# A change to a kernel

A Trainium2 kernel in raw Bass. Each change is traced through the code before it is run; then its result is given, and at the end why.

## The inputs

From the reference program:

~~~python
kernel_name = 'mk_conv_preact_d1_conv_nchw256_r2_0708f7'
_drawn_inputs = setup_inputs
def setup_inputs(seed: int=0):
    np.random.seed(seed)
    _w = jnp.asarray
    def _rec_inputs():
        import jax
        import jax.numpy as jnp
        _gk = jax.random.key(seed)
        x = 7.22e-05 + 1 * jax.random.normal(jax.random.fold_in(_gk, 1), (32, 128, 32, 32), jnp.float32)
        return x
    x = _rec_inputs()
    def _L0_conv_setup():
        import jax, jax.numpy as jnp
        import numpy as np
        EPS = 1e-05
        def _bn(x, gamma, beta, axes, ch_shape):
            mean = jnp.mean(x, axis=axes, keepdims=True)
            var = jnp.var(x, axis=axes, keepdims=True)
            xn = (x - mean) * jax.lax.rsqrt(var + EPS)
            return xn * gamma.reshape(ch_shape) + beta.reshape(ch_shape)
        key = jax.random.key(seed)
        ks = jax.random.split(key, 5)
        b, d, n1, n2 = (32, 128, 32, 32)
        k_dim, h, v = (16, 4, 32)
        n = n1 * n2
        m = n
        std_kv = 1.0 / np.sqrt(d)
        std_q = 1.0 / np.sqrt(d * k_dim)
        return {'x': jax.random.normal(ks[0], (b, d, n1, n2), jnp.float32), 'Wq': jax.random.normal(ks[1], (k_dim * h, d), jnp.float32) * std_q, 'Wk': jax.random.normal(ks[2], (k_dim, d), jnp.float32) * std_kv, 'Wv': jax.random.normal(ks[3], (v, d), jnp.float32) * std_kv, 'E': jax.random.normal(ks[4], (n, m, k_dim), jnp.float32), 'gamma_v': jnp.ones((m,), jnp.float32), 'beta_v': jnp.zeros((m,), jnp.float32), 'gamma_q': jnp.ones((k_dim,), jnp.float32), 'beta_q': jnp.zeros((k_dim,), jnp.float32)}
    _L0_conv_all = _L0_conv_setup()
    _L0_conv_in = {k: v for k, v in _L0_conv_all.items() if k in ('Wq', 'Wk', 'Wv', 'E', 'gamma_v', 'beta_v', 'gamma_q', 'beta_q')}
    del _L0_conv_all
    return {'x': x, 'L0_conv_Wq': _L0_conv_in['Wq'], 'L0_conv_Wk': _L0_conv_in['Wk'], 'L0_conv_Wv': _L0_conv_in['Wv'], 'L0_conv_E': _L0_conv_in['E'], 'L0_conv_gamma_v': _L0_conv_in['gamma_v'], 'L0_conv_beta_v': _L0_conv_in['beta_v'], 'L0_conv_gamma_q': _L0_conv_in['gamma_q'], 'L0_conv_beta_q': _L0_conv_in['beta_q']}
def setup_inputs(seed=0):
    import zlib
    import numpy as np
    out = dict(_drawn_inputs(seed))
    spreads = {'L0_conv_gamma_v': (1.0, 0.2),
     'L0_conv_beta_v': (0.0, 0.1),
     'L0_conv_gamma_q': (1.0, 0.2),
     'L0_conv_beta_q': (0.0, 0.1)}
    factors = {'L0_conv_Wk': 8.0}
    for name, (base, spread) in spreads.items():
        noise = np.random.default_rng([zlib.crc32(name.encode()), seed]).standard_normal(out[name].shape)
        drawn = base * np.exp(spread * noise) if base else spread * noise
        out[name] = jnp.asarray(drawn.astype(out[name].dtype))
    for name, factor in factors.items():
        out[name] = (out[name] * factor).astype(out[name].dtype)
    return out
~~~

## The kernel

This version passes the check below. Parts that the changes do not touch are left out, as marked.

~~~python
import concourse.bass as bass
from concourse import mybir
from contextlib import ExitStack
def lambda_conv_kernel(nc: bass.Bass, x, Wq, Wk, Wv, E, gamma_v, beta_v, gamma_q, beta_q, out):
    f32 = mybir.dt.float32
    f32r = mybir.dt.float32r
    ALU = mybir.AluOpType
    ACT = mybir.ActivationFunctionType
    AX = mybir.AxisListType
    P = 128
    B, C, H, W = x.shape
    D = C
    J = H * W // D
    N = H * W
    KD = Wk.shape[0]
    NH = Wq.shape[0] // KD
    V = Wv.shape[0]
    A = P // V
    G = B // A
    BV = B * V
    BH = B * NH
    QC, KC = KD * NH, KD
    PC = QC + KC + V
    TN = P // KD
    TILES = N // TN
    PAIRS = TILES // 2
    HALF = P // 2
    BANK = 512
    MJ = J // 2
    BC = BV // 2
    NP = 7
    PLAIN = 3
    PPB = 4
    BLOCKS = PAIRS // PPB
    GROUPS = PAIRS // 2
    GN = 4 * TN
    QT = 4
    GB = 4
    SLOTS = 3 * GB
    MAIN = 2 * GB
    BATCHES = [(0, 1), (1, 1), (2, 2), (4, 2), (6, 2)] + [(b, GB) for b in range(2 * GB, B, GB)]
    ACT_NORMED, ACT_BATCHES = 4, 3
    QS = 3
    V_PARTS = (range(0, 2), range(2, J))
    GN_C = C // 32
    EPS = 1e-5
    ctx = ExitStack()
    def sb(name, shape, dt=f32, stack=ctx):
        return stack.enter_context(nc.sbuf_tensor(name, shape, dt))
    with ctx:
# ... lines 51 to 137 left out
        pos = sb("pos", [P, 2, 2, BV])
        ps_a = ctx.enter_context(nc.psum_tensor("ps_a", [P, 2, BV], f32))
        ps_b = ctx.enter_context(nc.psum_tensor("ps_b", [P, 2, BV], f32))
        q_dram = nc.dram_tensor("q_dram", (C, A, J * KD, G * NH), f32).ap()
        bank_a, bank_b, bank_c = ps_a[:, 0, 0:BANK], ps_a[:, 0, BANK:BV], ps_a[:, 1, 0:BANK]
        bank_d = ps_a[:, 1, BANK:BV]
# ... lines 144 to 147 left out
        V_HI_SLOT = [0, 2, 3, 1, 4, 6, 5]
        B12_HI_SLOT, B12_LO_SLOT = 1, 6
        FIRST_SLOTS = ((0, 1, 2, 3), (4, 5, 6, 0), (1, 2, 3, 4))
        def raw_block(t, half, col):
            return t[:, half * MJ:(half + 1) * MJ, col * BC:(col + 1) * BC]
        def value_raw(i):
            return (raw_block(v_nat, 0, 0), t_raw[:, 1], t_raw[:, 0], raw_block(v_nat, 0, 1),
                    raw_block(v_nat, 1, 0), t_raw[:, 2], raw_block(v_nat, 1, 1))[i]
        def value_lo(i):
            return (raw_block(b_lo, 0, 0), t_lo[:, 1], t_lo[:, 0], raw_block(b_lo, 0, 1),
                    raw_block(b_lo, 1, 0), t_lo[:, 2], raw_block(b_lo, 1, 1))[i]
        def value_hi(i):
            return v_hi[:, V_HI_SLOT[i]]
        def e_block(tile, half):
            return e_nat[:, tile * TN:(tile + 1) * TN, half * MJ * KD:(half + 1) * MJ * KD
                         ].rearrange("p n (j k) -> p j n k", j=MJ)
        def e_source(i):
            return (e_block(0, 0), s_buf[:, 1], s_buf[:, 0], e_block(1, 0),
                    e_block(0, 1), e_block(1, 1), e_block(0, 1))[i]
        def first_block(n):
            return e_block(n % 2, n // 2)
        BANK_OF = ((bank_a, bank_a, bank_b, bank_a, bank_c, bank_a, bank_b),
                   (bank_d, bank_a, bank_b, bank_a, bank_c, bank_a, bank_b))
        STARTS = ((True, False, True, False, True, False, False), (True, True, True, False, True, False, False))
        BANKS = ((bank_a, 0, 0), (bank_b, 0, 1), (bank_c, 1, 0), (bank_d, 1, 1))
        ACDB, DACB = (0, 2, 3, 1), (3, 0, 2, 1)
        FINISH = (ACDB, ACDB, DACB)
        STOPS = (False, False, False, False, True, True, True)
        def x_in(s):
            return x_main[:, s] if s < MAIN else x_more[:, s - MAIN]
        def slots(k):
            b, count = BATCHES[k]
            return slice(b % SLOTS, b % SLOTS + count)
        def sem(name):
            return ctx.enter_context(nc.semaphore(name))
# ... lines 183 to 242 left out
        product_done = sem("product_done")
        evacuated = sem("evacuated")
        q_blk_loaded = [sem(f"q_blk_loaded{i}") for i in range(2)]
        q_diag_ready = sem("q_diag_ready")
        queried = sem("queried")
        res_loaded = sem("res_loaded")
        res_added = sem("res_added")
        res_stored = sem("res_stored")
# ... lines 251 to 257 left out
        def _(sp):
            def load_x(b, i):
                sp.dma_start(x_in(i), x_v[:, bass.ds(b, 1), :]).then_inc(x_loaded[i], 16)
            def held(value):
                return value if isinstance(value, int) else sp.snap(value)
            def load_e(p, tile):
                n = held(p * (2 * TN) + tile * TN)
                sp.dma_start(e_nat[:, tile * TN:(tile + 1) * TN], e_v[:, bass.ds(n, TN), :]).then_inc(e_loaded[tile], 16)
            def next_e(p):
                sp.wait_ge(e_lo_ready, p * NP + NP - 1)
                load_e(p + 1, 1)
                sp.wait_ge(e_lo_ready, p * NP + NP)
                load_e(p + 1, 0)
            def load_q(m, buf):
                sp.dma_start(q_blk[:, buf * QT:(buf + 1) * QT, :].rearrange("p c (a f) -> p (c a) f", a=A),
                             q_dram_v[:, bass.ds(held(m * (QT * A)), QT * A), :]).then_inc(q_blk_loaded[buf], 16)
            def load_res(grp, half):
                at = held(grp * GN)
                for a in range(A):
                    sp.dma_start(res[a * V:(a + 1) * V, :, half, :],
                                 x_q[:, a * G * NH:(a + 1) * G * NH, bass.ds(at, GN)]).then_inc(res_loaded, 16)
            def store_res(grp, half, begin=0, end=GN, rows=range(G * NH)):
                at = held(grp * GN + begin)
                for a in range(A):
                    sp.dma_start(out_q[:, a * G * NH + rows.start:a * G * NH + rows.stop, bass.ds(at, end - begin)],
                                 res[a * V:(a + 1) * V, rows.start:rows.stop, half, begin:end]).then_inc(res_stored, 16)
            def store_q(a):
                sp.wait_ge(proj_read, 8 * a + 8)
                sp.dma_start(q_dram[:, a], q_nat[:, a % QS].rearrange("p j k g h -> p (j k) (g h)")
                             ).then_inc(q_stored[a % QS], 16)
# ... lines 288 to 318 left out
            next_e(2)
            sp.wait_ge(q_diag_ready, 2)
            load_q(2, 0)
            sp.wait_ge(res_added, 2)
            store_res(0, 0)
            def even_loads(p, grp, half):
                next_e(p)
                sp.wait_ge(res_added, p)
                store_res(grp - 1, 1 - half)
            def odd_loads(p, grp, half, queries=True):
                next_e(p)
                sp.wait_ge(res_stored, grp * (16 * A))
                load_res(grp + 1, 1 - half)
                if queries:
                    sp.wait_ge(q_diag_ready, p + 1)
                    load_q(grp + 2, half)
            odd_loads(3, 1, 1)
            sp.wait_ge(queried, PPB)
            with sp.Fori(1, BLOCKS - 1) as blk:
                for half in range(2):
                    even_loads(blk * PPB + 2 * half, blk * 2 + half, half)
                    odd_loads(blk * PPB + 2 * half + 1, blk * 2 + half, half)
            even_loads(PAIRS - 4, GROUPS - 2, 0)
            odd_loads(PAIRS - 3, GROUPS - 2, 0, queries=False)
            even_loads(PAIRS - 2, GROUPS - 1, 1)
            sp.wait_ge(res_added, PAIRS - 1)
            store_res(GROUPS - 1, 1, 0, 2 * TN)
            sp.wait_ge(res_added, PAIRS)
            store_res(GROUPS - 1, 1, 2 * TN, GN, range(0, G * NH // 2))
            sp.wait_ge(res_added, PAIRS + 1)
            store_res(GROUPS - 1, 1, 2 * TN, GN, range(G * NH // 2, G * NH))
            sp.wait_ge(res_stored, (GROUPS + 2) * 16 * A)
        @block.gpsimd
        def _(pool):
            steps = [0]
            def link(ins):
                steps[0] += 1
                ins.then_inc(pool_step, 1)
                pool.wait_ge(pool_step, steps[0])
            pool.memset(ident[:], 0.0).then_inc(memsets, 1)
            pool.memset(group_avg[:], 1.0 / (4 * GN_C)).then_inc(memsets, 1)
            pool.memset(row_mask[:], 1.0).then_inc(memsets, 1)
            pool.memset(ones[:], 1.0).then_inc(consts, 1)
            pool.memset(inv_p[:], 1.0 / (P * 2 * A)).then_inc(consts, 1)
            pool.memset(minus_half[:], -0.5).then_inc(consts, 1)
            pool.wait_ge(memsets, 3)
            pool.affine_select(out=ident[:], in_=ident[:], compare_op=ALU.not_equal, fill=1.0, base=0,
# ... lines 366 to 378 left out
            def norm_images(k):
# ... lines 380 to 390 left out
                for i in range(sl.start, sl.stop):
                    xi = x_in(i)
                    pool.tensor_scalar(xi, xi, gn_rstd[:, i:i + 1], gn_bias[:, i:i + 1],
                                       ALU.mult, ALU.add).then_inc(x_normed, 1)
            def shift_keys(a):
                pool.wait_ge(key_spread_ready, a + 1)
                pool.tensor_tensor(keys[:, :, :, a], keys[:, :, :, a], key_spread[:].unsqueeze(1).to_broadcast([P, J, G, KD]),
                                   ALU.subtract).then_inc(keys_shifted, 1)
            def sum_keys(a):
                pool.wait_ge(keys_exp, a + 1)
                if a > 0:
                    pool.wait_ge(exp_summed, a)
                link(pool.tensor_tensor(level[:], keys[:, 0:4, :, a], keys[:, 4:8, :, a], ALU.add))
                link(pool.tensor_tensor(level[:, 0:2], level[:, 0:2], level[:, 2:4], ALU.add))
                of_a = exp_sum[:].rearrange("p (g a k) -> p g a k", a=A, k=KD)[:, :, a]
                pool.tensor_tensor(of_a, level[:, 0], level[:, 1], ALU.add).then_inc(exp_summed, 1)
            def values_rstd(part):
                js = slice(V_PARTS[part].start, V_PARTS[part].stop)
                pool.wait_ge(v_var_ready, part + 1)
                pool.tensor_tensor(v_rstd[:, js], v_var[:, js], minus_half[:, js], ALU.pow).then_inc(v_rstd_ready, 1)
            def first_lo(n):
                pool.wait_ge(e_hi_ready, n + 1 if n < 3 else NP)
                pool.tensor_tensor(e_lo[:, FIRST_SLOTS[0][n]], first_block(n), e_hi[:, FIRST_SLOTS[0][n]].bitcast(f32),
                                   ALU.subtract).then_inc(e_lo_ready, 1 if n < 3 else 4)
            def queries_rstd():
                pool.wait_ge(q_var_ready, 1)
                pool.tensor_tensor(q_tmp[:, 1:2], q_tmp[:, 0:1], minus_half[:, 0:1], ALU.pow).then_inc(q_rstd_ready, 1)
            def e_sums(p, first=False):
                pool.wait_ge(e_loaded[1], p * 16 + 16)
                if not first:
                    pool.wait_ge(e_lo_ready, p * NP - NP + 3)
                pool.tensor_tensor(s_buf[:, 0], e_block(1, 0), e_block(1, 1), ALU.add).then_inc(s_ready, 1)
                pool.wait_ge(s_ready, p * 4 - 4 * PLAIN + 1)
                pool.wait_ge(e_loaded[0], p * 16 + 16)
                pool.tensor_tensor(s_buf[:, 1], s_buf[:, 0], e_block(0, 0), ALU.subtract).then_inc(s_ready, 1)
                a21 = e_block(1, 0)
                pool.tensor_tensor(a21, e_block(0, 0), a21, ALU.subtract).then_inc(s_ready, 1)
            def e_last_sum(p):
                pool.wait_ge(e_lo_ready, p * NP + 5)
                pool.wait_ge(s_ready, p * 4 - 4 * PLAIN + 2)
                a12 = e_block(0, 1)
                pool.tensor_tensor(a12, a12, s_buf[:, 1], ALU.subtract).then_inc(s_ready, 1)
# ... lines 433 to 453 left out
            def pair(p):
                e_sums(p + 1)
                e_last_sum(p + 1)
# ... lines 457 to 465 left out
        def _(act):
            act.wait_ge(w_transposed, 1)
            nc.scalar.activation(w_cols[:], ps_a[:, 0, 0:PC], ACT.Copy).then_inc(w_ready, 1)
            def read_xt(b, i, first):
                act.wait_ge(x_transposed, b + 1)
                if not (first and i < 2):
                    act.wait_ge(projected, b - 1)
                nc.scalar.activation(x_t[:, i % 2], ps_a[:, i % 2], ACT.Copy).then_inc(xt_ready, 1)
            def read_proj(b, a, i, slot):
                act.wait_ge(projected, b + 1)
                pr = ps_b[:, i % 2].rearrange("p (j f) -> p j f", f=P)
                nc.scalar.activation(v_nat[:, :, i * P + a * V:i * P + (a + 1) * V],
                                     pr[:, :, QC + KC:PC], ACT.Copy).then_inc(values_read, 1)
                nc.scalar.activation(keys[:, :, i, a],
                                     pr[:, :, QC:QC + KC], ACT.Copy)
                nc.scalar.activation(q_nat[:, slot, :, :, i, :],
                                     pr[:, :, 0:QC].rearrange("p j (k h) -> p j k h", h=NH),
                                     ACT.Copy).then_inc(proj_read, 1)
            def exp_keys(a):
                act.wait_ge(keys_shifted, a + 1)
                nc.scalar.activation(keys[:, :, :, a], keys[:, :, :, a], ACT.Exp).then_inc(keys_exp, 1)
            def first_hi(p, n):
                if n < 2:
                    act.wait_ge(e_loaded[n], p * 16 + 16)
                if (p, n) in ((1, 3), (2, 0)):
                    act.wait_ge(half_done, 1)
                if (p, n) in ((2, 1), (2, 2)):
                    act.wait_ge(first_summed, 4)
                if (p, n) == (2, 3):
                    act.wait_ge(half_done, 2)
                ins = nc.scalar.activation(e_hi[:, FIRST_SLOTS[p][n]], first_block(n), ACT.Copy)
                ins.then_inc(e_hi_ready, 1 if n < 3 else 4)
# ... lines 498 to 512 left out
            def first_values_hi(c):
                nc.scalar.activation(v_hi[:, c, 0], v_nat[:, 0, c * BC:(c + 1) * BC], ACT.Identity, bias=v_shift[:, 0:1],
                                     scale=v_scale[:, 0:1]).then_inc(v_hi_first if c == 0 else v_hi_ready, 1)
            def values_hi(j):
                s = (0, 4)[j // MJ]
                nc.scalar.activation(v_hi[:, s:s + 2, j % MJ], v_nat[:, j].rearrange("p (c v) -> p c v", c=2), ACT.Identity,
                                     bias=v_shift[:, j:j + 1], scale=v_scale[:, j:j + 1]).then_inc(v_hi_ready, 1)
            def normalise(j):
                act.wait_ge(v_hi_ready, j + 1)
                nc.scalar.activation(v_nat[:, j], v_nat[:, j], ACT.Identity, bias=v_shift[:, j:j + 1],
                                     scale=v_scale[:, j:j + 1]).then_inc(v_normed_act, 1)
            def t_hi(i, n):
                act.wait_ge(t_ready, n)
                nc.scalar.activation(value_hi(i), value_raw(i), ACT.Copy).then_inc(t_hi_ready, 1)
            def norm_image(b, k):
                act.wait_ge(gn_biased, k + 1)
                xi = x_in(b)
                nc.scalar.activation(xi, xi, ACT.Identity, bias=gn_bias[:, b:b + 1], scale=gn_rstd[:, b:b + 1]
                                     ).then_inc(x_normed_act, 1)
# ... lines 532 to 576 left out
            def norm_queries(p, i, part):
                if part.start == 0:
                    if i % 2 == 0:
                        act.wait_ge(q_blk_loaded[i // 2], (p // PPB) * 16 + 16)
                    if i % 2 == 0 and not (isinstance(p, int) and p == 0):
                        act.wait_ge(queried, p)
                of = q_blk[:, (i % 4) * 2:(i % 4) * 2 + 2].rearrange("p t f -> p (t f)")
                to = q_diag[:, i % 2].rearrange("p t (f n) -> p n (t f)", n=TN)
                for n in part:
                    ins = nc.scalar.activation(to[:, n], of, ACT.Identity, bias=q_shift_n[:, n:n + 1], scale=q_scale_n[:, n:n + 1])
                if part.stop == TN:
                    ins.then_inc(q_diag_ready, 1)
            ALL = range(0, TN)
            PARTS = (range(0, 2), range(2, 4), range(4, 5), range(5, 6), range(6, 7), range(7, 8))
            def pair(p, i, last):
                split_hi(p, 6)
                if last:
                    norm_queries(p, i, ALL)
                else:
                    for n in range(NP - 1):
                        norm_queries(p, i, PARTS[n])
                        split_hi(p + 1, n)
# ... lines 599 to 623 left out
        def _(dve):
            steps = [0]
            def link(ins):
                steps[0] += 1
                ins.then_inc(dve_step, 1)
                dve.wait_ge(dve_step, steps[0])
# ... lines 630 to 649 left out
            def gn_finish(k):
                dve.wait_ge(gn_summed, k + 1)
                nc.vector.tensor_reduce(gn_out[:, slots(k)], gn_ps[:, 0:12 * BATCHES[k][1]].rearrange("p (b n s) -> p b s n", n=4, s=3),
                                        AX.X, ALU.add).then_inc(gn_read, 1)
            def value_stats(a, at, images=range(G), js=range(J)):
                dve.wait_ge(values_read, 8 * a + images.stop)
                for j in js:
                    of_a = v_nat[:, j].rearrange("p (g a v) -> p g a v", a=A, v=V)[:, images.start:images.stop, a]
                    ins = nc.vector.bn_stats(v_stats[:, j, at], of_a)
                return ins
            def some_query_stats(a, ks):
                dve.wait_ge(proj_read, 8 * a + 8)
                for k in ks:
                    ins = nc.vector.bn_stats(q_stats[:, k, a], q_nat[:, a % QS, :, k].rearrange("p j g h -> p j (g h)"))
                return ins
            def split_lo(p, i):
                dve.wait_ge(e_hi_ready, p * NP + i + 1)
                nc.vector.tensor_tensor(e_lo[:, i], e_source(i), e_hi[:, i].bitcast(f32),
                                        ALU.subtract).then_inc(e_lo_ready, 1)
            def first_lo(p, n):
                if (p, n) == (1, 0):
                    dve.wait_ge(e_lo_ready, NP)
                dve.wait_ge(e_hi_ready, p * NP + (n + 1 if n < 3 else NP))
                nc.vector.tensor_tensor(e_lo[:, FIRST_SLOTS[p][n]], first_block(n), e_hi[:, FIRST_SLOTS[p][n]].bitcast(f32),
                                        ALU.subtract).then_inc(e_lo_ready, 1 if n < 3 else 4)
            def value_split_lo(i):
                nc.vector.tensor_tensor(value_lo(i), value_raw(i), value_hi(i).bitcast(f32),
                                        ALU.subtract).then_inc(v_lo_ready, 1)
            def t_split_lo(i, n):
                dve.wait_ge(t_hi_ready, n)
                nc.vector.tensor_tensor(value_lo(i), value_raw(i), value_hi(i).bitcast(f32),
                                        ALU.subtract).then_inc(t_lo_ready, 1)
            def keys_max(a):
                dve.wait_ge(proj_read, 8 * a + 8)
                if a > 0:
                    dve.wait_ge(key_max_turned, a)
                link(nc.vector.tensor_tensor(top_level[:], keys[:, 0:4, :, a], keys[:, 4:8, :, a], ALU.max))
                link(nc.vector.tensor_tensor(top_level[:, 0:2], top_level[:, 0:2], top_level[:, 2:4], ALU.max))
                nc.vector.tensor_tensor(key_max[:], top_level[:, 0], top_level[:, 1], ALU.max).then_inc(key_max_ready, 1)
            def keys_top(a):
                dve.wait_ge(key_max_turned, a + 1)
                link(nc.vector.tensor_reduce(key_top[:], turned_ps, AX.X, ALU.max))
                if a > 0:
                    dve.wait_ge(key_top_spread, a)
                nc.vector.tensor_scalar(key_diag[:], ident[:], key_top[:], None, ALU.mult).then_inc(key_diag_ready, 1)
            def copy_key_top(a):
                dve.wait_ge(key_top_spread, a + 1)
                if a > 0:
                    dve.wait_ge(keys_shifted, a)
                nc.vector.tensor_copy(key_spread[:].rearrange("p g k -> p (g k)"), spread_ps).then_inc(key_spread_ready, 1)
            def group(a):
                value_stats(a, a)
                keys_max(a)
# ... lines 703 to 754 left out
            def evacuate_head(p, odd):
                dve.wait_ge(product_done, p * NP - PLAIN * NP + 1)
                ins = nc.vector.tensor_tensor(head[:], BANK_OF[odd][0], content[:, 0:BC], ALU.add)
                if odd:
                    for t in range(2):
                        ins = nc.vector.tensor_tensor(pos[:, odd, t, BC:BV], bank_d, content[:, BC:BV], ALU.add)
                ins.then_inc(evacuated, 1)
            def evacuate_a(p, n, to, plus):
                dve.wait_ge(product_done, p * NP - PLAIN * NP + n)
                nc.vector.tensor_tensor(to, bank_a, plus, ALU.add).then_inc(evacuated, 1)
            left, right = slice(0, BC), slice(BC, BV)
            def evacuate_u2(p, odd):
                if odd:
                    dve.wait_ge(evacuated, p * NP + 1)
                evacuate_a(p, 2, pos[:, odd, 0, right], pos[:, odd, 0, right] if odd else content[:, right])
            def evacuate_u3(p, odd):
                if odd:
                    dve.wait_ge(evacuated, p * NP + 1)
                evacuate_a(p, 4, pos[:, odd, 1, right], pos[:, odd, 1, right] if odd else content[:, right])
            def evacuate_c22(p, odd):
                dve.wait_ge(evacuated, p * NP + 3)
                nc.vector.tensor_tensor(pos[:, odd, 1, right], bank_b, pos[:, odd, 1, right], ALU.add).then_inc(evacuated, 1)
            def evacuate_c11(p, odd):
                dve.wait_ge(product_done, p * NP - PLAIN * NP + 5)
                dve.wait_ge(evacuated, p * NP + 1)
                nc.vector.tensor_tensor(pos[:, odd, 0, left], bank_c, head[:], ALU.add).then_inc(evacuated, 1)
            def evacuate_c21(p, odd):
                if odd:
                    dve.wait_ge(evacuated, p * NP + 1)
                evacuate_a(p, 6, pos[:, odd, 1, left], head[:] if odd else content[:, left])
            def evacuate_c12(p, odd):
                dve.wait_ge(product_done, p * NP - PLAIN * NP + 7)
                dve.wait_ge(evacuated, p * NP + 2)
                nc.vector.tensor_tensor(pos[:, odd, 0, right], bank_b, pos[:, odd, 0, right], ALU.add).then_inc(evacuated, 1)
            def evacuate_first(p):
                for n, (bank, t, col) in enumerate(BANKS[n] for n in FINISH[p]):
                    cols = (left, right)[col]
                    dve.wait_ge(first_summed, p * 4 + n + 1)
                    if n == 0 and p > 1:
                        dve.wait_ge(queried, p - 1)
                    nc.vector.tensor_tensor(pos[:, p % 2, t, cols], bank, content[:, cols], ALU.add
                                            ).then_inc(evacuated, 4 if n == 0 else 1)
            def add_out(p):
                if p % 2 == 0:
                    dve.wait_ge(res_loaded, max(p // 2 + 1, 2) * (16 * A))
                dve.wait_ge(queried, p + 1)
                r = res[:, :, (p // 2) % 2, (p % 2) * 2 * TN:(p % 2 + 1) * 2 * TN].rearrange("v f (t n) -> v f t n", t=2)
                s = ps_b[:, 0, 0:BANK].rearrange("v (t f n) -> v f t n", t=2, n=TN)
                nc.vector.tensor_tensor(r, s, r, ALU.add).then_inc(res_added, 1)
            def add_group(p, half):
                dve.wait_ge(res_loaded, p * (8 * A) + 16 * A)
                dve.wait_ge(queried, p + 2)
                r = res[:, :, half].rearrange("v f (t n) -> v f t n", t=4)
                s = ps_b[:, 0].rearrange("v (t f n) -> v f t n", t=4, n=TN)
                nc.vector.tensor_tensor(r, s, r, ALU.add).then_inc(res_added, 2)
            def add_half(p, half):
                dve.wait_ge(queried, p + 1 + half)
                rows = slice(half * G * NH // 2, (half + 1) * G * NH // 2)
                r = res[:, :, (p // 2) % 2, (p % 2) * 2 * TN:(p % 2 + 1) * 2 * TN].rearrange("v f (t n) -> v f t n", t=2)
                s = ps_b[:, 0, half * BANK:(half + 1) * BANK].rearrange("v (t f n) -> v f t n", t=2, n=TN)
                nc.vector.tensor_tensor(r[:, rows], s[:, rows], r[:, rows], ALU.add).then_inc(res_added, 1)
            def lam_scale():
                dve.wait_ge(lam_summed, 1)
                for a in range(A):
                    rows = slice(a * V, a * V + KD)
                    ins = nc.vector.reciprocal(inv_sum[rows], sum_ps[rows])
                link(ins)
                dve.wait_ge(lam_zeroed, 1)
                for a in range(A):
                    rows = slice(a * V, a * V + KD)
                    nc.vector.tensor_tensor(lam_diag[rows].rearrange("p (g a v) -> p a g v", a=A, v=V)[:, a],
                                            lam_ps[rows].rearrange("p (g v) -> p g v", v=V),
                                            inv_sum[rows].unsqueeze(2).to_broadcast([KD, G, V]), ALU.mult
                                            ).then_inc(lam_masked, G // A)
            def query_moments():
                dve.wait_ge(q_stats_done, A)
                sets = q_stats[:].rearrange("p k a (e s) -> p k (a e) s", s=3)
                link(nc.vector.tensor_tensor(sets[:, :, :, 0], sets[:, :, :, 1], sets[:, :, :, 1], ALU.mult))
                link(nc.vector.tensor_reduce(q_sum[:], sets.rearrange("p k n s -> p k s n"), AX.X, ALU.add))
                link(nc.vector.scalar_tensor_tensor(q_sq[:], q_sum[:, :, 2], 1.0 / (G * J * NH // 2), q_sum[:, :, 0], ALU.mult, ALU.add))
                nc.vector.tensor_copy(q_in[:, 0], q_sum[:, :, 1].unsqueeze(1).to_broadcast([P, TN, KD]))
                nc.vector.tensor_copy(q_in[:, 1], q_sq[:].unsqueeze(1).to_broadcast([P, TN, KD])).then_inc(q_moments, 1)
            def query_affine():
                dve.wait_ge(q_averaged, 1)
                link(nc.vector.tensor_copy(q_out[:], q_ps))
                link(nc.vector.tensor_tensor(q_tmp[:, 2:3], q_out[:, 0:1], q_out[:, 0:1], ALU.mult))
                link(nc.vector.tensor_tensor(q_tmp[:, 0:1], q_out[:, 1:2], q_tmp[:, 2:3], ALU.subtract))
                nc.vector.tensor_scalar(q_tmp[:, 0:1], q_tmp[:, 0:1], EPS, None, ALU.add).then_inc(q_var_ready, 1)
                dve.wait_ge(q_rstd_ready, 1)
                link(nc.vector.tensor_tensor(q_scale[:], q_tmp[:, 1:2], gam_q[:], ALU.mult))
                link(nc.vector.tensor_tensor(q_tmp[:, 3:4], q_out[:, 0:1], q_scale[:], ALU.mult))
                link(nc.vector.tensor_tensor(q_shift[:], bet_q[:], q_tmp[:, 3:4], ALU.subtract))
                nc.vector.tensor_scalar(q_scale_n[:], row_mask[:], q_scale[:], None, ALU.mult)
                nc.vector.tensor_scalar(q_shift_n[:], row_mask[:], q_shift[:], None, ALU.mult).then_inc(q_affine, 1)
            value_stats(A - 1, A - 1, range(G - 2))
            def affine(part):
                js = slice(V_PARTS[part].start, V_PARTS[part].stop)
                dve.wait_ge(params_loaded, 16 * (2 + 2 * TN))
                dve.wait_ge(v_rstd_ready, part + 1)
                link(nc.vector.tensor_tensor(v_scale[:, js], v_rstd[:, js], gam_v[:, js], ALU.mult))
                link(nc.vector.tensor_tensor(v_tmp[:, js], v_mv[:, js, 0], v_scale[:, js], ALU.mult))
                nc.vector.tensor_tensor(v_shift[:, js], bet_v[:, js], v_tmp[:, js], ALU.subtract).then_inc(v_affine, 1)
            for part, js in enumerate(V_PARTS):
                link(value_stats(A - 1, A, range(G - 2, G), js))
# ... lines 859 to 866 left out
            def normalise(j):
                dve.wait_ge(v_affine, 1)
                dve.wait_ge(v_hi_ready, j + 1)
                nc.vector.tensor_scalar(v_nat[:, j], v_nat[:, j], v_scale[:, j:j + 1], v_shift[:, j:j + 1],
                                        ALU.mult, ALU.add).then_inc(v_normed, 1)
            keys_max(A - 1)
            normalise(0)
# ... lines 874 to 939 left out
            evacuate_u2(PLAIN, 1)
            def pair(p, i, first=False, last=False):
                odd = i % 2
                if not first:
                    evacuate_c12(p - 1, 1 - odd)
                split_lo(p, 6)
                evacuate_head(p, odd)
                if last:
                    add_out(p - 1)
                elif not odd:
                    add_group(p - 2, 1 - i // 2)
                evacuate_u2(p, odd)
                if not last:
                    split_lo(p + 1, 0)
                    split_lo(p + 1, 1)
                evacuate_u3(p, odd)
                evacuate_c22(p, odd)
                if not last:
                    split_lo(p + 1, 2)
                evacuate_c11(p, odd)
                if not last:
                    split_lo(p + 1, 3)
                evacuate_c21(p, odd)
                if not last:
                    split_lo(p + 1, 4)
                    split_lo(p + 1, 5)
# ... lines 966 to 969 left out
            evacuate_c11(PLAIN, 1)
            split_lo(PPB, 1)
            split_lo(PPB, 2)
            evacuate_c21(PLAIN, 1)
            for n in range(3, NP - 2):
                split_lo(PPB, n)
            evacuate_c12(PLAIN, 1)
            split_lo(PPB, NP - 2)
            for i in range(PPB):
                pair(PPB + i, i, first=(i == 0))
            with dve.Fori(2, BLOCKS - 1) as blk:
                for i in range(PPB):
                    pair(blk * PPB + i, i)
            for i in range(PPB):
                pair((BLOCKS - 1) * PPB + i, i, last=(i == PPB - 1))
            add_half(PAIRS - 1, 0)
            evacuate_c12(PAIRS - 1, 1)
            add_half(PAIRS - 1, 1)
        @block.tensor
        def _(pe):
            def warm(count):
                for n in range(count):
                    nc.tensor.transpose(ps_a[:, 1, 0:P], ident[:], ident[:])
            pe.wait_ge(consts, 6)
            warm(12)
            def gn_average(k, reads):
                pe.wait_ge(gn_stats, k + 1)
                if reads:
                    pe.wait_ge(proj_read, reads)
                nc.tensor.matmul(gn_ps[:, 0:12 * BATCHES[k][1]], group_avg[:],
                                 bn6[:, slots(k)].rearrange("p b h e s -> p (b h e s)"), start=True, stop=True).then_inc(gn_summed, 1)
            def transpose_image(b, i):
                if b < ACT_NORMED:
                    pe.wait_ge(x_normed_act, b + 1)
                else:
                    pe.wait_ge(x_normed, b + 1 - ACT_NORMED)
                if b >= 2:
                    pe.wait_ge(xt_ready, b - 1)
                for j in range(J):
                    ins = nc.tensor.transpose(ps_a[:, i % 2, j * C:(j + 1) * C], x_in(b % SLOTS)[:, j * D:(j + 1) * D], ident[:])
                ins.then_inc(x_transposed, 1)
            def project(b, i):
                pe.wait_ge(xt_ready, b + 1)
                if b in AVERAGE_AT:
                    pe.wait_ge(gn_read, AVERAGE_AT[b] + 1)
                if b >= 2:
                    pe.wait_ge(proj_read, b - 1)
                for j in range(J):
                    ins = nc.tensor.matmul(ps_b[:, i % 2, j * P:j * P + PC], x_t[:, i % 2, j * C:(j + 1) * C], w_cols[:],
                                           start=True, stop=True)
                ins.then_inc(projected, 1)
            def turn_key_max(a, reads):
                pe.wait_ge(key_max_ready, a + 1)
                pe.wait_ge(proj_read, reads)
                nc.tensor.transpose(turned_ps, key_max[:].rearrange("p g k -> p (g k)"), ident[:]).then_inc(key_max_turned, 1)
            def spread_key_top(a):
                pe.wait_ge(ones_ready, 1)
                pe.wait_ge(key_diag_ready, a + 1)
                nc.tensor.matmul(spread_ps, ones_sq[:], key_diag[:], start=True, stop=True).then_inc(key_top_spread, 1)
            gn_average(0, 0)
            pe.wait_ge(weights_loaded, 16 * 3)
            nc.tensor.transpose(ps_a[:, 0, 0:PC], w_rows[:], ident[0:PC, 0:PC]).then_inc(w_transposed, 1)
            warm(4)
            pe.wait_ge(gn_read, 1)
# ... lines 1034 to 1036 left out
            AVERAGE_AT = {1: 3, 3: 4}
            for k in range(5, len(BATCHES)):
                AVERAGE_AT[4 * (k - 5) + 5] = k
            TURNED_AT, SPREAD_AT = {14: 0, 26: 1, 30: 2}, {15: 0, 27: 1, 31: 2}
# ... lines 1041 to 1060 left out
            warm(30)
            def lambda_part(part):
                if part == 0:
                    pe.wait_ge(keys_exp, A)
                    pe.wait_ge(v_normed, 2)
                else:
                    pe.wait_ge(v_normed_act, (0, 2, 4, 5)[part])
                if part == A - 1:
                    pe.wait_ge(v_normed, 3)
# ... lines 1070 to 1076 left out
            def sum_lambdas():
                pe.wait_ge(exp_summed, A)
                for g in range(G):
                    for a in range(A):
                        ins = nc.tensor.matmul(sum_ps[a * V:a * V + KD, g:g + 1],
                                               exp_sum[:, (g * A + a) * KD:(g * A + a + 1) * KD], ones[:], start=True, stop=True)
                ins.then_inc(lam_summed, 1)
            def spread_content():
                pe.wait_ge(same_k_ready, 1)
                pe.wait_ge(lam_masked, G)
                for s in range(B // TN):
                    cols = slice(s * TN * V, (s + 1) * TN * V)
                    ins = nc.tensor.matmul(ps_b[:, 1, cols], same_k[:], lam_diag[:, cols], start=True, stop=True)
                ins.then_inc(lam_spread, 1)
            def average_queries():
                pe.wait_ge(q_moments, 1)
                pe.wait_ge(lam_masked, G)
                pe.wait_ge(content_ready, 1)
                for s in range(2):
                    ins = nc.tensor.matmul(q_ps[:, s:s + 1], q_in[:, s].rearrange("p n k -> p (n k)"), inv_p[:],
                                           start=True, stop=True)
                ins.then_inc(q_averaged, 1)
            EVACUATED_BEFORE = ((-1, 1, 0, 2, -2, 3, 4), (-1, -1, 0, 2, -2, 3, 4))
            def plain_sums(p, j, passes, last=False, only=None):
                half, slots_of = j // MJ, FIRST_SLOTS[p]
                order = FINISH[p] if j == J - 1 or p == 0 else FINISH[p - 1]
                for at, (bank, tile, col) in enumerate(BANKS[n] for n in order):
# ... lines 1104 to 1108 left out
                    elif j >= MJ and p < 2 - col:
                        lo = (first_b21_lo, first_b22_lo)[col][:, j % MJ]
                    else:
                        lo = b_lo[:, j, col * BC:(col + 1) * BC]
                    slot = slots_of[2 * half + tile]
                    if p > 0 and j == 0:
                        pe.wait_ge(evacuated, p * NP - NP + (4, 5, 6, 7)[at])
                    for n, (e, v) in enumerate(((e_hi, hi), (e_lo, hi), (e_hi, lo))):
                        if n in passes:
                            ins = nc.tensor.matmul(bank, e[:, slot, j % MJ].rearrange("p n k -> p (n k)"), v,
                                                   start=(j == 0 and n == 0), stop=(j == J - 1 and n == 2),
                                                   skip_group_check=True)
                    if last:
                        ins.then_inc(first_summed, 1)
                return ins
            def product(p, odd, i, first=False, js=range(MJ)):
                pe.wait_ge(e_lo_ready, p * NP + i + 1)
                pe.wait_ge(evacuated, p * NP + (EVACUATED_BEFORE[odd][i] if i or not first else 4 - NP))
                if first and i in (1, 2, 3, 5):
                    pe.wait_ge(t_lo_ready, {1: 1, 2: 2, 3: 3, 5: 4}[i])
                hi, lo = value_hi(i), value_lo(i)
                for j in js:
                    for n, (e, v) in enumerate(((e_hi, hi), (e_lo, hi), (e_hi, lo))):
                        ins = nc.tensor.matmul(BANK_OF[odd][i], e[:, i, j].rearrange("p n k -> p (n k)"), v[:, j],
                                               start=(STARTS[odd][i] and j == 0 and n == 0),
                                               stop=(STOPS[i] and j == MJ - 1 and n == 2), skip_group_check=True)
                if js.stop == MJ:
                    ins.then_inc(product_done, 1)
            def query_images(odd, bank, groups=range(G)):
                for t in range(2):
                    for g in groups:
                        for a in range(A):
                            cols = slice((g * A + a) * V, (g * A + a + 1) * V)
                            to = bank * BANK + (t * G + g) * V
                            ins = nc.tensor.matmul(ps_b[a * V:(a + 1) * V, 0, to:to + V], pos[:, odd, t, cols],
                                                   q_diag[:, odd, t, (a * G + g) * V:(a * G + g + 1) * V], start=True, stop=True)
                return ins
            def query(p, first=False):
                pe.wait_ge(evacuated, p * NP + NP)
                pe.wait_ge(q_diag_ready, p + 1)
                if not first:
                    pe.wait_ge(res_added, p)
                query_images(p % 2, 0).then_inc(queried, 1)
            def query_group(p, apart=False):
                pe.wait_ge(evacuated, p * NP + 2 * NP)
                pe.wait_ge(q_diag_ready, p + 2)
                pe.wait_ge(res_added, p)
                query_images(0, 0)
                if apart:
                    product(p + 2, 0, 1)
                query_images(1, 1).then_inc(queried, 2)
            def query_half(p, half):
                pe.wait_ge(evacuated, p * NP + NP - 1 + half)
                pe.wait_ge(q_diag_ready, p + 1)
                pe.wait_ge(res_added, p)
                query_images(p % 2, half, range(half * G // 2, (half + 1) * G // 2)).then_inc(queried, 1)
            pe.wait_ge(e_lo_ready, 2)
            for j in range(J):
                if j == 0:
                    pe.wait_ge(v_hi_first, 1)
                    plain_sums(0, j, (0, 1), only=(0, 1))
                if j == MJ:
                    pe.wait_ge(e_lo_ready, NP)
                pe.wait_ge(v_hi_ready, j + 1)
                plain_sums(0, j, (0, 1), only=(2, 3) if j == 0 else None)
                if j == 1:
                    turn_key_max(A - 1, B)
                if j == 2:
                    spread_key_top(A - 1)
                if j >= MJ:
                    lambda_part(j - MJ)
# ... lines 1180 to 1207 left out
            def pairs(p):
                product(p, 0, 0)
                query_group(p - 2)
                for i in range(1, NP):
                    product(p, 0, i)
                for i in range(NP):
                    product(p + 1, 1, i)
            for i in range(NP):
                product(PLAIN, 1, i, first=True)
            with pe.Fori(2, GROUPS - 1) as grp:
                pairs(grp * 2)
            product(PAIRS - 2, 0, 0)
            query_group(PAIRS - 4, apart=True)
            for i in range(2, NP):
                product(PAIRS - 2, 0, i)
            product(PAIRS - 1, 1, 0)
            query(PAIRS - 2)
            for i in range(1, NP - 1):
                product(PAIRS - 1, 1, i)
            product(PAIRS - 1, 1, NP - 1, js=range(0, MJ // 2))
            query_half(PAIRS - 1, 0)
            product(PAIRS - 1, 1, NP - 1, js=range(MJ // 2, MJ))
            query_half(PAIRS - 1, 1)
_INS = ["x", "L0_conv_Wq", "L0_conv_Wk", "L0_conv_Wv", "L0_conv_E", "L0_conv_gamma_v", "L0_conv_beta_v",
        "L0_conv_gamma_q", "L0_conv_beta_q"]
def kernel(**inputs):
    import numpy as _np
    import concourse.bacc as _bacc
    from concourse import mybir as _mybir
    from concourse.bass_utils import run_bass_kernel_spmd as _run
    nc = _bacc.Bacc("TRN2", target_bir_lowering=False, num_devices=1)
    arrays, args = {}, []
    for name in _INS:
        a = _np.ascontiguousarray(inputs[name])
        arrays[f"in_{name}"] = a
        args.append(nc.dram_tensor(f"in_{name}", a.shape, _mybir.dt.from_np(a.dtype), kind="ExternalInput").ap())
    shape = arrays["in_x"].shape
    args.append(nc.dram_tensor("out_dram", shape, _mybir.dt.float32, kind="ExternalOutput").ap())
    lambda_conv_kernel(nc, *args)
    r = _run(nc, [arrays], core_ids=[0])
    return r.results[0]["out_dram"]
~~~

## The check

Each version is built for the chip and then run in the instruction-level simulator with its race detector on. The run must end, and the outputs must be finite and agree with the reference within bounds. A version can fail by a data race, a semaphore race, a deadlock, NaN or inf, wrong values, a read of memory that it has not written, or a refusal by the build. The simulator fills memory that was never written with NaN and refuses most reads of bytes that still belong to an earlier tile. The race detector takes semaphore waits and drains, with what follows from them, as order. Queue order serves between TensorE's matmuls and transposes, except in the row-tile case below; on another engine it does not order a compute instruction's write after an earlier compute instruction's read, whatever the distance. It also counts as data races, when nothing orders them, two engines on one PSUM bank and 32-partition quadrant, reads included; two matmuls from different row tiles of one tiling mode into one bank and quadrant; and two Pool instructions in which different Q7 cores both read or both write the same 16 partitions, the cores being counted from each operand's start partition. A wait on an engine's compute instruction covers its earlier compute instructions. Most reads of SBUF or PSUM bytes last written under another tensor's name are refused, padding included.

## Change 1, to the kernel above

~~~diff
--- before.py
+++ after.py
@@ -346,8 +346,10 @@
             sp.wait_ge(res_added, PAIRS)
             store_res(GROUPS - 1, 1, 2 * TN, GN, range(0, G * NH // 2))
             sp.wait_ge(res_added, PAIRS + 1)
-            store_res(GROUPS - 1, 1, 2 * TN, GN, range(G * NH // 2, G * NH))
-            sp.wait_ge(res_stored, (GROUPS + 2) * 16 * A)
+            store_res(GROUPS - 1, 1, 2 * TN, GN, range(G * NH // 2, 3 * G * NH // 4))
+            sp.wait_ge(res_added, PAIRS + 2)
+            store_res(GROUPS - 1, 1, 2 * TN, GN, range(3 * G * NH // 4, G * NH))
+            sp.wait_ge(res_stored, (GROUPS + 3) * 16 * A)
         @block.gpsimd
         def _(pool):
             steps = [0]
@@ -807,12 +809,20 @@
                 r = res[:, :, half].rearrange("v f (t n) -> v f t n", t=4)
                 s = ps_b[:, 0].rearrange("v (t f n) -> v f t n", t=4, n=TN)
                 nc.vector.tensor_tensor(r, s, r, ALU.add).then_inc(res_added, 2)
-            def add_half(p, half):
-                dve.wait_ge(queried, p + 1 + half)
-                rows = slice(half * G * NH // 2, (half + 1) * G * NH // 2)
+            LAST_GROUPS = (range(0, G // 2), range(G // 2, 3 * G // 4), range(3 * G // 4, G))
+            def add_part(p, part):
+                dve.wait_ge(queried, p + 1 + part)
+                groups = LAST_GROUPS[part]
+                rows = slice(groups.start * NH, groups.stop * NH)
                 r = res[:, :, (p // 2) % 2, (p % 2) * 2 * TN:(p % 2 + 1) * 2 * TN].rearrange("v f (t n) -> v f t n", t=2)
-                s = ps_b[:, 0, half * BANK:(half + 1) * BANK].rearrange("v (t f n) -> v f t n", t=2, n=TN)
+                s = ps_b[:, part // 2, (part % 2) * BANK:(part % 2 + 1) * BANK].rearrange("v (t f n) -> v f t n", t=2, n=TN)
                 nc.vector.tensor_tensor(r[:, rows], s[:, rows], r[:, rows], ALU.add).then_inc(res_added, 1)
+            def evacuate_last(p, part):
+                dve.wait_ge(product_done, p * NP - PLAIN * NP + 7 + part)
+                dve.wait_ge(evacuated, p * NP + 2)
+                half = slice(part * (BC // 2), (part + 1) * (BC // 2))
+                nc.vector.tensor_tensor(pos[:, p % 2, 0, right][:, half], bank_b[:, half], pos[:, p % 2, 0, right][:, half],
+                                        ALU.add).then_inc(evacuated, 1)
             def lam_scale():
                 dve.wait_ge(lam_summed, 1)
                 for a in range(A):
@@ -982,9 +992,11 @@
                     pair(blk * PPB + i, i)
             for i in range(PPB):
                 pair((BLOCKS - 1) * PPB + i, i, last=(i == PPB - 1))
-            add_half(PAIRS - 1, 0)
-            evacuate_c12(PAIRS - 1, 1)
-            add_half(PAIRS - 1, 1)
+            add_part(PAIRS - 1, 0)
+            evacuate_last(PAIRS - 1, 0)
+            evacuate_last(PAIRS - 1, 1)
+            add_part(PAIRS - 1, 1)
+            add_part(PAIRS - 1, 2)
         @block.tensor
         def _(pe):
             def warm(count):
@@ -1121,7 +1133,7 @@
                     if last:
                         ins.then_inc(first_summed, 1)
                 return ins
-            def product(p, odd, i, first=False, js=range(MJ)):
+            def product(p, odd, i, first=False, js=range(MJ), cols=slice(0, BC)):
                 pe.wait_ge(e_lo_ready, p * NP + i + 1)
                 pe.wait_ge(evacuated, p * NP + (EVACUATED_BEFORE[odd][i] if i or not first else 4 - NP))
                 if first and i in (1, 2, 3, 5):
@@ -1129,7 +1141,7 @@
                 hi, lo = value_hi(i), value_lo(i)
                 for j in js:
                     for n, (e, v) in enumerate(((e_hi, hi), (e_lo, hi), (e_hi, lo))):
-                        ins = nc.tensor.matmul(BANK_OF[odd][i], e[:, i, j].rearrange("p n k -> p (n k)"), v[:, j],
+                        ins = nc.tensor.matmul(BANK_OF[odd][i][:, cols], e[:, i, j].rearrange("p n k -> p (n k)"), v[:, j, cols],
                                                start=(STARTS[odd][i] and j == 0 and n == 0),
                                                stop=(STOPS[i] and j == MJ - 1 and n == 2), skip_group_check=True)
                 if js.stop == MJ:
@@ -1139,8 +1151,8 @@
                     for g in groups:
                         for a in range(A):
                             cols = slice((g * A + a) * V, (g * A + a + 1) * V)
-                            to = bank * BANK + (t * G + g) * V
-                            ins = nc.tensor.matmul(ps_b[a * V:(a + 1) * V, 0, to:to + V], pos[:, odd, t, cols],
+                            to = bank % 2 * BANK + (t * G + g) * V
+                            ins = nc.tensor.matmul(ps_b[a * V:(a + 1) * V, bank // 2, to:to + V], pos[:, odd, t, cols],
                                                    q_diag[:, odd, t, (a * G + g) * V:(a * G + g + 1) * V], start=True, stop=True)
                 return ins
             def query(p, first=False):
@@ -1157,11 +1169,13 @@
                 if apart:
                     product(p + 2, 0, 1)
                 query_images(1, 1).then_inc(queried, 2)
-            def query_half(p, half):
-                pe.wait_ge(evacuated, p * NP + NP - 1 + half)
-                pe.wait_ge(q_diag_ready, p + 1)
-                pe.wait_ge(res_added, p)
-                query_images(p % 2, half, range(half * G // 2, (half + 1) * G // 2)).then_inc(queried, 1)
+            LAST_GROUPS = (range(0, G // 2), range(G // 2, 3 * G // 4), range(3 * G // 4, G))
+            def query_part(p, part):
+                pe.wait_ge(evacuated, p * NP + NP - 1 + part)
+                if part == 0:
+                    pe.wait_ge(q_diag_ready, p + 1)
+                    pe.wait_ge(res_added, p)
+                query_images(p % 2, part, LAST_GROUPS[part]).then_inc(queried, 1)
             pe.wait_ge(e_lo_ready, 2)
             for j in range(J):
                 if j == 0:
@@ -1225,9 +1239,11 @@
             for i in range(1, NP - 1):
                 product(PAIRS - 1, 1, i)
             product(PAIRS - 1, 1, NP - 1, js=range(0, MJ // 2))
-            query_half(PAIRS - 1, 0)
-            product(PAIRS - 1, 1, NP - 1, js=range(MJ // 2, MJ))
-            query_half(PAIRS - 1, 1)
+            query_part(PAIRS - 1, 0)
+            product(PAIRS - 1, 1, NP - 1, js=range(MJ // 2, MJ), cols=slice(0, BC // 2))
+            product(PAIRS - 1, 1, NP - 1, js=range(MJ // 2, MJ), cols=slice(BC // 2, BC))
+            query_part(PAIRS - 1, 1)
+            query_part(PAIRS - 1, 2)
 _INS = ["x", "L0_conv_Wq", "L0_conv_Wk", "L0_conv_Wv", "L0_conv_E", "L0_conv_gamma_v", "L0_conv_beta_v",
         "L0_conv_gamma_q", "L0_conv_beta_q"]
 def kernel(**inputs):
~~~

### Trace

Constants: B=32, C=P=128, J=8, KD=16, NH=4, V=32, A=4, G=8, TN=8, PAIRS=64, GROUPS=32, BANK=BC=512, BV=1024, MJ=4, NP=7, PLAIN=3.

1. Hunks in order.
- sp tail: the last store becomes two, rows 16:24 and 24:32. New wait `res_added` 66, final `res_stored` multiple GROUPS+3.
- dve: `add_half` becomes `add_part` (three parts, `ps_b` banks 0, 1, 2). New `evacuate_last` reads `bank_b` by 256-column halves, writes `pos`, increments `evacuated`.
- dve tail: calls add 0, evacuate 0, evacuate 1, add 1, add 2.
- pe `product`: new `cols` on output and moving operand.
- pe `query_images`: output bank becomes `bank // 2`, `bank % 2`.
- pe: `query_half` becomes `query_part`.
- pe tail: the last product's second part is split by columns into two calls, followed by query parts 1 and 2.

2. Are the store counts right? Groups 0..30 store once each, giving 31 stores. The last group stores at begin 0, then rows 0:16, 16:24 and 24:32, giving 4. The total is 35 stores of A=4 DMAs, or 35·64. The wait is (32+3)·16·4 = 35·64. These agree.

3. Is `res_added` consistent? `add_out(62)` brings it to 63. The three `add_part` calls bring it to 64, 65 and 66. SP waits 64 before rows 0:16, 65 before 16:24 and 66 before 24:32. The parts' rows are groups 0..3, 4..5 and 6..7 times NH=4, so 0:16, 16:24 and 24:32. Each store follows the add that writes its rows.

4. Is `queried` consistent? `query(62)` brings it to 63, and the query parts make 64, 65 and 66. `add_part` waits p+1+part = 64, 65, 66. One engine increments in order, so no other increment meets these waits.

5. `query_images` addresses. Old calls pass bank 0 or 1, so `bank // 2` is 0 and `bank % 2` is the bank, unchanged. Part 2 writes `ps_b[.., 1, 0:512]` at (t·8+g)·32 with g in 6..7, and `add_part` 2 reads `ps_b[:, 1, 0:512]`, rows 24:32. For t=0, g=6 the write begins at column 192, and row 24 with n=8 also begins at 192. The bytes read are written under the same tensor.
Earlier users of `ps_b[:, 1]` seen in print include `project`, `read_proj` and `spread_content`. `average_queries` has PE wait `content_ready` long before; the line that sets it is left out. `proj_read` waits cover the projection. Part 2 is the new use of that bank at the tail, and DVE reads it only after `queried` 66.

6. Do the query parts overlap an add in one bank? Query part 1 writes bank 1 of `ps_b` while `add_part(63, 0)` may read bank 0. Query part 2 writes bank 2 while add part 1 may read bank 1. The banks differ. The earlier reads of banks 0 and 1, by `add_group` and `add_out(62)`, are closed by `pe.wait_ge(res_added, p)` at 63 in part 0; parts 1 and 2 follow it on PE.

7. `evacuated` and `pos`. Pair 63 without its c12 leaves 63·7+6 = 447. `evacuate_last` makes 448, then 449. Query part 0 waits 447 and reads groups 0..3, columns 0:512. Part 1 waits 448 and reads columns 512:768, written by half 0:256 of `right`. Part 2 waits 449 and reads 768:1024. The t=1 right columns come from `evacuate_c22`, already counted. DVE's write of `right` while part 0 reads `left` touches disjoint bytes, and no PSUM is involved.

8. `product_done`. Pairs 3..62 give 60·7 = 420 and pair 63's products 0..5 give 426. The call with js 0:2 does not increment, since `js.stop` is 2. The js 2:4 call on columns 0:256 makes 427, and the one on 256:512 makes 428. `evacuate_last` waits 441−21+7 = 427 for part 0 and 428 for part 1. There is no deadlock, and each half's sums are complete when read.

9. Accumulation. Product 6 has `STARTS[1][6]` False, so neither column half clears bits; both add to the partial sums left in `bank_b` by product 2 and by the js 0:2 call. Each half receives all four j over the two calls. The operands `v[:, j, cols]` of [P, 4, 512] blocks and `bank_b[:, cols]` are legal, 256 columns inside one bank. Values would be right if accesses did not collide.

10. Can DVE read `bank_b` while PE still writes it? Part 0 of `evacuate_last` runs after
`dve.wait_ge(product_done, p * NP - PLAIN * NP + 7 + part)`, value 427. That increment is on the last matmul of the lower half. PE's next instructions are the upper-half call: its waits are `e_lo_ready` ≥ 448 and `evacuated` ≥ 63·7+4 = 445, both already met. It issues six matmuls (j=2,3, three passes) into `bank_b[:, 256:512]`, all 128 partitions. Meanwhile DVE reads `bank_b[:, 0:256]`, also all partitions.
Columns are disjoint, but `bank_b = ps_a[:, 0, 512:1024]` is a single 2 KiB bank. The Trainium skill's PSUM page says two engines on one bank and 32-partition quadrant collide even at disjoint columns, a TensorE write against a VectorE read included.

11. Does anything else order them? DVE's preceding `add_part(63, 0)` waits only `queried` 64, which PE raises before both halves. The `evacuated` wait p·NP+2 is old. PE waits for 448 only in `query_part(63, 1)`, after the upper half. So in neither direction is there an edge between DVE's read and those six matmuls. The old code read `bank_b` after 427, which then followed all product 6 matmuls; the split removed that cover. Part 1 waits 428, after the last matmul, so it is clean.

12. Weighing. Counts, addresses, stores and sums close. The conflict of step 10 is unordered on every schedule, and no build rule or hang precedes it in the printed lines. Left-out code (such as `split_hi`, `plain_pair`) is not needed for it. The forecast is a data race, in the form of a PSUM bank conflict on `bank_b` between `evacuate_last(63, 0)` and the upper half of product 6.

Verdict before the run: it fails with a data race (chance of passing: 4 in 100).

### Result

The version failed with a data race.

~~~text
PsumBankConflict: PSUM bank conflict (core 0): DVE READ(ps_a) and the earlier PE WRITE(ps_a) both use PSUM bank 1, partitions 0-31, and nothing orders them: the earlier instruction is PE instruction #10361 and engine DVE is only synchronized with PE instructions through #10355.
Prior Instruction I-5127 :  PE Matmult out=[dt.float32@ps_a_set+768:[[2048, 128], [1, 256]]] in=[dt.float32r@b_lo_set+7936:[[8192, 128], [1, 256]], dt.float32r@e_hi_set+3456:[[3584, 128], [1, 128]]] start_tensor_calc=False stop_tensor_calc=True tile_size=(128, 128) tile_position=(0, 0)  update:S[product_done]++1
Current Instruction I-2677 : DVE TensorTensor wait:S[evacuated]>=443 out=[dt.float32@pos_set+2560:[[4096, 128], [1, 256]]] in=[dt.float32@ps_a_set+512:[[2048, 128], [1, 256]], dt.float32@pos_set+2560:[[4096, 128], [1, 256]]] op=AluOpType.add  update:S[evacuated]++1
~~~

## Trying a fix

Step 10 found it: `ps_a+512` is the lower half of `bank_b`, read by `evacuate_last(63, 0)`; `ps_a+768` is its upper half. DVE's wait for 427 covers PE through #10355, six matmuls before #10361, which raises `product_done` to 428. Part 0 must wait for 428 too.

~~~diff
--- before.py
+++ after.py
@@ -819,5 +819,5 @@
                 nc.vector.tensor_tensor(r[:, rows], s[:, rows], r[:, rows], ALU.add).then_inc(res_added, 1)
             def evacuate_last(p, part):
-                dve.wait_ge(product_done, p * NP - PLAIN * NP + 7 + part)
+                dve.wait_ge(product_done, p * NP - PLAIN * NP + 8)
                 dve.wait_ge(evacuated, p * NP + 2)
                 half = slice(part * (BC // 2), (part + 1) * (BC // 2))
~~~

Both evacuations now follow the last matmul into `bank_b`, and PE writes only `ps_b` afterwards. The count 428 is reached without waiting for either evacuation, since the upper half needs only `evacuated` 445, so no deadlock arises. The split evacuations, query parts and stores remain. The remaining risk is a fault hidden behind the first, chiefly in the new use of `ps_b[:, 1]`, whose earlier readers are partly left out; the printed waits make that unlikely. Chance of passing: 90 in 100.

The patched version passed the check.

The run confirms that with both evacuations behind `product_done` 428 the check finds no fault, nor one hidden behind the first; the patched version was not run on a chip. The patch cures the fault. It gives up the overlap of the lower half's evacuation with the upper half's matmuls, so the column split of the last product serves no wait any more: nothing waits for 427. The split evacuations, query parts and stores remain.

## Why change 1 failed

The deciding rule is bank × 32-partition quadrant, not bytes: two engines may not use one such piece of PSUM unordered, whatever the columns. The message and the Trainium skill's PSUM page both state it. In the old code the 427 increment came after every matmul of product 6, so that one wait protected the whole of `bank_b`.

A chip is exposed as well: the PSUM page reports a hardware error and mostly wrong reads when two such accesses overlap in time, disjoint columns included (not run for this kernel).

The trace in hindsight. The forecast was right; steps 10 and 11 decided it and hold. Step 6 is loose in one place: `add_part(63, 0)` cannot still be reading bank 0 when query part 1 writes, because that part waits `evacuated` 448, which DVE raises after `add_part(63, 0)`. Step 7 likewise speaks of DVE writing `right` while part 0 reads `left`, but `add_part(63, 0)` first waits `queried` 64, so the write comes after part 0. Both slips allow more overlap than there is, and neither touches the verdict. Step 5 rested in part on `content_ready`, whose setting line is left out. The patched version keeps the same use of `ps_b[:, 1]` and the same store, `queried` and `res_added` counts, which settles those for the checker.

To carry over. When an accumulating matmul is split by columns so that another engine can read the finished part early, check whether the later matmuls still write the same PSUM bank and quadrant, because disjoint columns do not keep the two engines apart. If they do, the two accesses need an order between them, or one of them another bank or quadrant.
